# A change to a kernel

A Trainium2 kernel in Tile. Each change is traced through the code before it is run; then its result is given, and at the end why.

## The inputs

From the reference program:

~~~python
kernel_name = 'mk_adaln_d1_jaxref_r8_a389e4'
~~~

The reference program's inputs, by name, type and shape:

~~~text
L0_attn_x: float32 [16, 512, 128]
L0_attn_wq: float32 [128, 128]
L0_attn_bq: float32 [128]
L0_attn_wk: float32 [128, 128]
L0_attn_bk: float32 [128]
L0_attn_wv: float32 [128, 128]
L0_attn_bv: float32 [128]
L0_attn_wo: float32 [128, 128]
L0_attn_bo: float32 [128]
L0_ffn_gate_w: float32 [8, 128]
L0_ffn_w1: float32 [8, 128, 128]
L0_ffn_w2: float32 [8, 128, 128]
L0_ffn_w3: float32 [8, 128, 128]
L0_ffn_w1s: float32 [1, 128, 128]
L0_ffn_w2s: float32 [1, 128, 128]
L0_ffn_w3s: float32 [1, 128, 128]
L0_c: float32 [16, 128]
L0_wmod: float32 [128, 768]
~~~

## The kernel

This version passes the check below.

~~~python
import math
from contextlib import ExitStack
import numpy as np
import concourse.bass as bass
import concourse.tile as tile
from concourse import mybir
from concourse._compat import with_exitstack
F32 = mybir.dt.float32
BF16 = mybir.dt.bfloat16
I32 = mybir.dt.int32
AF = mybir.ActivationFunctionType
ALU = mybir.AluOpType
AX = mybir.AxisListType
PSUM = bass.MemoryType.PSUM
DRAM = bass.MemoryType.DRAM
P = 128
B, S, D = 16, 512, 128
H, DH, WINDOW = 16, 8, 32
E = 8
NT = S // P
QB = 64
NB = S // QB
QM = 32
KM = QM + 2 * WINDOW
U = 128
NU = S // U
G, J = 4, 4
SP = S + 2 * WINDOW
EPS = 1e-5
SCALE = DH ** -0.5
NEG = -1e30
GROUPS = (3, 3, 3, 3, 2)
SORTED = sum(GROUPS)
MAX_T = 4 * max(GROUPS)
QUAD = 4
def quads_of(nb):
    return -(-(2 * nb * NT + E - 1) // QUAD)
MAX_R = QUAD * quads_of(max(GROUPS))
@with_exitstack
def adaln_block(ctx: ExitStack, tc: tile.TileContext, x, wq, bq, wk, bk, wv, bv, wo, bo,
                gate_w, w1, w2, w3, w1s, w2s, w3s, c, wmod, k_wide, k_onehot, out):
    nc = tc.nc
    const = ctx.enter_context(tc.tile_pool(name="const", bufs=1))
    dram = ctx.enter_context(tc.tile_pool(name="dram", bufs=1, space=DRAM))
    x_p = ctx.enter_context(tc.tile_pool(name="x", bufs=6))
    wk_p = ctx.enter_context(tc.tile_pool(name="wk", bufs=3))
    def mm(o, lhsT, rhs, start=True, stop=True):
        nc.tensor.matmul(o, lhsT, rhs, start=start, stop=stop)
    small = const.tile([27, D], F32, name="small")
    nc.scalar.dma_start(out=small[0:16, :], in_=c)
    setup = ctx.enter_context(tc.tile_pool(name="setup", bufs=1))
    wmod_sb = wk_p.tile([P, QUAD, 3 * D], F32, tag="wg", name="wmod_sb", bufs=3).rearrange("p k c -> p (k c)")[:, 0 : 6 * D]
    nc.scalar.dma_start(out=wmod_sb, in_=wmod)
    n_first = 140
    wide_1 = const.tile([P, n_first], F32, name="wide_1")
    nc.sync.dma_start(out=wide_1, in_=k_wide[:, 0:n_first])
    ident = wide_1[:, 0:128]
    rank = wide_1[:, 128:136]
    head_of_row = wide_1[:, 136:140]
    xs = {}
    def load_x(b):
        if b < B:
            xs[b] = x_p.tile([P, NT, D], F32, tag="x", name=f"x{b}")
            nc.sync.dma_start(out=xs[b], in_=x[b].rearrange("(t p) d -> p t d", p=P))
    load_x(0)
    w_in_all = wk_p.tile([P, QUAD, D], F32, tag="xg", name="w_in", bufs=3)
    w_in = [w_in_all[:, n, :] for n in range(4)]
    nc.scalar.dma_start(out=w_in[0], in_=wq)
    nc.sync.dma_start(out=w_in[1], in_=wk)
    for n, v in enumerate((bq, bk)):
        nc.scalar.dma_start(out=small[24 + n : 25 + n, :], in_=v.unsqueeze(0))
    nc.sync.dma_start(out=small[16:24, :], in_=gate_w)
    nc.sync.dma_start(
        out=small[26:27, :].rearrange("o (n g c) -> o n g c", n=2, g=G),
        in_=bv.unsqueeze(0).rearrange("o (g n c) -> o n g c", n=2, g=G),
    )
    nc.sync.dma_start(out=w_in[2], in_=wv)
    packed = const.tile([P, k_onehot.shape[1]], BF16, name="packed")
    nc.sync.dma_start(out=packed, in_=k_onehot)
    ident_bf = packed[:, 0:128]
    query_of = packed[:, 128:256]
    band_m = packed[:, 256 : 256 + 3 * 4 * KM].rearrange("p (v i k) -> p v i k", v=3, i=4)
    n0 = 256 + 12 * KM
    band_w = packed[:, n0 : n0 + 2 * P].rearrange("p (h k) -> p h k", h=2)
    n0 += 2 * P
    add_w = packed[:, n0 : n0 + 3 * P].rearrange("p (v k) -> p v k", v=3)
    n0 += 3 * P
    pieces_0 = packed[:, n0 : n0 + 512]
    n0 += 512
    before = packed[:, n0 : n0 + P]
    n0 += P
    ones = packed[:, n0 : n0 + P]
    n0 += P
    onehot = packed[0 : 3 * E, n0 : n0 + E * P].rearrange("p (e k) -> p e k", e=E)
    load_x(1)
    wide_2 = const.tile([P, k_wide.shape[1] - n_first], F32, name="wide_2")
    nc.sync.dma_start(out=wide_2, in_=k_wide[:, n_first:])
    upto = wide_2[:, 0:64].rearrange("p (e k) -> p e k", e=E)
    count = wide_2[:, 64:192]
    full = wide_2[:, 192:208]
    load_x(2)
    nc.sync.dma_start(out=w_in[3], in_=wo)
    bo_rows = setup.tile([B, D], F32, name="bo_rows")
    nc.sync.dma_start(out=bo_rows, in_=bo.unsqueeze(0).to_broadcast([B, D]))
    ws_sb = const.tile([P, 3, D], F32, name="ws_sb")
    w1s_sb, w3s_sb, w2s_sb = (ws_sb[:, n, :] for n in range(3))
    experts = dram.tile([E, P, 3 * D], F32, name="experts")
    apart = const.tile([1, 1], F32, name="apart")
    zero = const.tile([P, D], F32, name="zero")
    neg_half = const.tile([P, NT], F32, name="neg_half")
    NPC = 5
    pieces_of = [const.tile([P, 4, G, 32], BF16, name=f"pieces{n}") for n in range(NPC)]
    NVO = 3
    v_own_of = [const.tile([P, 2, 4 * 8 * 32 + 16], F32, name=f"v_own{n}") for n in range(NVO)]
    smallT = const.tile([P, 27], F32, name="smallT")
    modT = const.tile([P, 6, B], F32, name="modT")
    wT = [const.tile([P, D], F32, name=f"wT{n}") for n in range(4)]
    wqT, wkT, wvT, woT = wT
    gate_wT = smallT[:, 16:24]
    bq_c, bk_c = (smallT[:, 24 + n : 25 + n] for n in range(2))
    mod_rows = dram.tile([B, 5, D], F32, name="mod_rows")
    def mod(m, b):
        return modT[:, m, b : b + 1]
    def rows_of(b, m0, m1, t):
        nc.sync.dma_start(
            out=t, in_=mod_rows[b : b + 1, m0:m1, :].rearrange("b m d -> b (m d)").to_broadcast([P, (m1 - m0) * D])
        )
    first_of = [sum(GROUPS[:g]) for g in range(len(GROUPS))] + list(range(SORTED, B))
    group_of = [g for g, nb in enumerate((*GROUPS, *[1] * (B - SORTED))) for _ in range(nb)]
    scores = [const.tile([P, nb * NT, E], F32, name=f"scores{g}") for g, nb in enumerate(GROUPS)]
    scores += [const.tile([P, NT, E], F32, name=f"scores_all{b}") for b in range(SORTED, B)]
    table = [dram.tile([MAX_R * P, D], F32, name=f"table{n}") for n in range(2)]
    result = [dram.tile([quads_of(nb) * QUAD * P, D], F32, name=f"result{g}") for g, nb in enumerate(GROUPS)]
    with ExitStack() as c1:
        act = c1.enter_context(tc.tile_pool(name="act", bufs=2))
        tiny = c1.enter_context(tc.tile_pool(name="tiny", bufs=4))
        ps_s = c1.enter_context(tc.tile_pool(name="ps_s", bufs=3, space=PSUM))
        ps_m = c1.enter_context(tc.tile_pool(name="ps_m", bufs=2, space=PSUM))
        def misc(name):
            return ps_m.tile([P, 512], F32, tag="m", name=name)
        def moments(b, name):
            stats = tiny.tile([P, NT, 6], F32, tag="stats", name=f"stats_{name}")
            mv = tiny.tile([P, NT, 2], F32, tag="mv", name=f"mv_{name}")
            for t in range(NT):
                nc.vector.bn_stats(stats[:, t, :], xs[b][:, t, :])
            for t in range(NT):
                nc.vector.bn_aggr(mv[:, t, :], stats[:, t, :])
            veps = tiny.tile([P, NT], F32, tag="veps", name=f"veps_{name}")
            rstd = tiny.tile([P, NT], F32, tag="rstd", name=f"rstd_{name}")
            shift = tiny.tile([P, NT], F32, tag="shift", name=f"shift_{name}")
            nc.gpsimd.tensor_scalar_add(veps, mv[:, :, 1], EPS)
            nc.gpsimd.tensor_tensor(rstd, veps, neg_half, ALU.pow)
            nc.gpsimd.tensor_scalar_mul(shift, mv[:, :, 0], -1.0)
            nc.gpsimd.tensor_tensor(shift, shift, rstd, ALU.mult)
            return rstd, shift
        def normalized(b, name, rstd, shift):
            xn = wk_p.tile([P, NT, D], F32, tag="xn", name=f"xn_{name}", bufs=1)
            for t in range(NT):
                nc.scalar.activation(
                    xn[:, t, :], xs[b][:, t, :], AF.Identity, bias=shift[:, t : t + 1], scale=rstd[:, t : t + 1]
                )
            return xn
        def transposed_to(ps, src):
            for t in range(NT):
                nc.tensor.transpose(ps[:, t * P : (t + 1) * P], src[:, t, :], ident)
        def padded(tag, b):
            t = act.tile([P, SP], F32, tag=tag, name=f"{tag}_{b}")
            nc.gpsimd.memset(t[:, 0:WINDOW], 0.0)
            nc.gpsimd.memset(t[:, SP - WINDOW : SP], 0.0)
            return t
        def turned_once(n, w):
            ps = misc(f"w_{n}")
            nc.tensor.transpose(ps[:, 0:D], w, ident)
            nc.vector.tensor_copy(wT[n], ps[:, 0:D])
        def modulated(m0, m1):
            ps = misc(f"mod_{m0}")
            for m in range(m0, m1):
                mm(ps[:, (m - m0) * B : (m - m0 + 1) * B], wmod_sb[:, m * D : (m + 1) * D], smallT[:, 0:B])
            nc.vector.tensor_copy(modT[:, m0:m1, :].rearrange("p m b -> p (m b)"), ps[:, 0 : (m1 - m0) * B])
        def before_first():
            half = setup.tile([B, D], F32, name="half")
            nc.scalar.activation(half, small[0:16, :], AF.Tanh, scale=0.5)
            turned_once(0, w_in[0])
            turned_once(1, w_in[1])
            nc.vector.scalar_tensor_tensor(half, half, 1.0, small[0:16, :], ALU.add, ALU.mult)
            nc.vector.tensor_scalar_mul(small[0:16, :], half, 0.5)
            ps = misc("small")
            nc.tensor.transpose(ps[:, 0:27], small, ident[0:27, 0:27])
            nc.vector.tensor_copy(smallT, ps[:, 0:27])
            modulated(0, 2)
            nc.vector.tensor_scalar_add(modT[:, 1, :], modT[:, 1, :], 1.0)
            turned_once(2, w_in[2])
        def zero_but_ones(t):
            nc.gpsimd.memset(t, 0.0)
            nc.gpsimd.memset(
                t[:, :, 0 : 4 * 8 * 32].rearrange("p s (m c) -> p s m c", c=32)[:, :, :, DH : DH + 1], 1.0
            )
        def operands():
            for t in v_own_of[:2]:
                zero_but_ones(t)
            for t in pieces_of[:2]:
                nc.gpsimd.tensor_copy(t.rearrange("p i g r -> p (i g r)"), pieces_0)
        def more_operands():
            for t in pieces_of[2:]:
                nc.gpsimd.tensor_copy(t.rearrange("p i g r -> p (i g r)"), pieces_0)
            zero_but_ones(v_own_of[2])
            nc.gpsimd.memset(zero, 0.0)
        def gate(t, shape, name):
            mag = setup.tile(shape, F32, name=f"mag_{name}")
            nc.vector.scalar_tensor_tensor(mag, t, -1.0, t, ALU.mult, ALU.max)
            nc.vector.tensor_scalar_max(mag, mag, 0.25)
            sign = setup.tile(shape, F32, name=f"sign_{name}")
            nc.vector.tensor_scalar(sign, t, 0.0, 2.0, ALU.is_ge, ALU.mult)
            nc.vector.scalar_tensor_tensor(t, sign, -1.0, mag, ALU.add, ALU.mult)
        def before_second():
            for n, w in enumerate((w1s, w3s, w2s)):
                nc.sync.dma_start(out=ws_sb[:, n, :], in_=w[0])
            ps = misc("rows")
            mm(ps[0:B, :], smallT[:, 0:B], wmod_sb[:, 2 * D : 6 * D])
            rows = wk_p.tile([P, QUAD, 3 * D], F32, tag="wg", name="setup_rows", bufs=3).rearrange("p k c -> p (k c)")[0:B, 0 : 5 * D]
            rows = rows.rearrange("b (m d) -> b m d", d=D)
            nc.vector.tensor_copy(rows[:, 0, :], ps[0:B, 0:D])
            nc.vector.tensor_copy(rows[:, 2:5, :].rearrange("p m d -> p (m d)"), ps[0:B, D : 4 * D])
            nc.vector.tensor_scalar_add(rows[:, 3, :], rows[:, 3, :], 1.0)
            for m in (0, 4):
                gate(rows[:, m, :], [B, D], f"rows{m}")
            yield
            wo_pairs = wk_p.tile([P, QUAD, D], F32, tag="xg", name="wo_pairs", bufs=3)[:, 0, :]
            nc.vector.tensor_copy(
                wo_pairs.rearrange("p (n g c) -> p n g c", n=2, g=G),
                w_in[3].rearrange("p (g n c) -> p n g c", n=2, g=G),
            )
            turned_once(3, wo_pairs)
            bv_c = setup.tile([P, B], F32, name="bv_c")
            nc.vector.tensor_copy(bv_c, smallT[:, 26:27].to_broadcast([P, B]))
            ps = misc("bo")
            mm(ps[0:B, 0:D], bv_c, wT[3])
            nc.vector.tensor_tensor(rows[:, 1, :], ps[0:B, 0:D], bo_rows, ALU.add)
            nc.vector.tensor_tensor(rows[:, 1, :], rows[:, 1, :], rows[:, 0, :], ALU.mult)
            nc.sync.dma_start(out=mod_rows[:, :, :], in_=rows)
            yield
            modulated(5, 6)
            gate(modT[:, 5, :], [P, B], "cols")
        def experts_and_zeros():
            for n, w in enumerate((w1, w3, w2)):
                nc.sync.dma_start(out=experts[:, :, n * D : (n + 1) * D], in_=w)
                yield
            for t in table:
                for n in range(0, MAX_R, 8):
                    nc.sync.dma_start(
                        out=t.rearrange("(r p) d -> p r d", p=P)[:, n : n + 8, :],
                        in_=zero.unsqueeze(1).to_broadcast([P, 8, D]),
                    )
                    yield
        class Batch:
            pass
        def project(b):
            m = made[b] = Batch()
            stat = moments(b, f"a{b}")
            yield
            xn = normalized(b, f"a{b}", *stat)
            yield
            m.hT = hT = padded("hT", b)
            ps = misc(f"xnT_{b}")
            transposed_to(ps, xn)
            nc.scalar.activation(hT[:, WINDOW : WINDOW + S], ps, AF.Identity, bias=mod(0, b), scale=mod(1, b))
            yield
            ps = misc(f"q_{b}")
            mm(ps, wqT, hT[:, WINDOW : WINDOW + S])
            qT = wk_p.tile([P, S], F32, tag="qT", name=f"qT_{b}", bufs=1)
            nc.scalar.activation(qT, ps, AF.Identity, bias=bq_c)
            m.q_own = act.tile([P, S // QM, J, QM], F32, tag="q_own", name=f"q_own_{b}")
            def separate(j):
                scaled = nc.vector.tensor_scalar_mul if b == 0 and j % 2 else nc.scalar.mul
                scaled(m.q_own[:, :, j, :], qT.rearrange("p (i q) -> p i q", q=QM), head_of_row[:, j : j + 1])
            yield
            separate(0)
            separate(1)
            yield
            ps = misc(f"k_{b}")
            mm(ps, wkT, hT[:, WINDOW : WINDOW + S])
            m.kT = kT = padded("kT", b)
            nc.scalar.activation(kT[:, WINDOW : WINDOW + S], ps, AF.Identity, bias=bk_c)
            separate(2)
            separate(3)
        def project_v(b):
            m = made[b]
            hT = m.hT
            m.v_own = []
            for half in range(2):
                ps = misc(f"v_{b}_{half}")
                for n in range(4):
                    i = half * 4 + n
                    mm(ps[:, n * D : (n + 1) * D], hT[:, i * QB : i * QB + P], wvT)
                t = v_own_of[(2 * b + half) % NVO]
                nc.scalar.copy(
                    t[:, :, 0 : 4 * 8 * 32].rearrange("p s (m c) -> p m s c", c=32)[:, :, :, 0:DH],
                    ps.rearrange("p (m s c) -> p m s c", s=2, c=DH),
                )
                m.v_own += [(t.rearrange("p s c -> p (s c)"), 8 * n) for n in range(4)]
                yield
        def edge(u):
            return 0 if u == 0 else 2 if u == NU - 1 else 1
        spare = []
        def score_banks(name):
            t = [ps_s.tile([P, 2, 512], F32, tag="s", name=f"{name}_{n}") for n in range(2)]
            return t, [t[g // 2][:, g % 2, :] for g in range(G)]
        def row_max(b, u, kT, q_own):
            neg = tiny.tile([P, 4, G], F32, tag="neg", name=f"neg_{b}_{u}")
            tiles, bank = score_banks(f"s_{b}_{u}")
            spare.append(tiles[1])
            for g in range(G):
                r = slice(32 * g, 32 * g + 32)
                mm(bank[g][:, 0 : 4 * KM], query_of[r], band_m[r, edge(u)].rearrange("p i k -> p (i k)"),
                   stop=False)
            for i in range(4):
                n = 4 * u + i
                for g in range(G):
                    r = slice(32 * g, 32 * g + 32)
                    mm(bank[g][:, i * KM : (i + 1) * KM], q_own[r, n].rearrange("p j q -> p (j q)"),
                       kT[r, n * QM : n * QM + KM], start=False, stop=i == 3)
            for n in range(2):
                nc.vector.tensor_reduce(
                    neg[:, :, 2 * n : 2 * n + 2].rearrange("p i g -> p g i"),
                    tiles[n][:, :, 0 : 4 * KM].rearrange("p g (i k) -> p g i k", i=4),
                    AX.X, ALU.max, negate=True,
                )
            pieces = pieces_of[(b * NU + u) % NPC]
            for n in range(3):
                nc.gpsimd.tensor_copy(pieces[:, :, :, n], neg)
                if n < 2:
                    nc.gpsimd.tensor_tensor(neg, neg, pieces[:, :, :, n], ALU.subtract)
            return pieces
        def shifts(b, u, pieces):
            ps = misc(f"neg_{b}_{u}")
            for i in range(4):
                mm(ps[:, i * P : (i + 1) * P], pieces[:, i].rearrange("p g r -> p (g r)"), ident_bf)
            sh = wk_p.tile([P, 512], BF16, tag="sh", name=f"sh_{b}_{u}")
            nc.scalar.copy(sh, ps)
            return sh
        def weights(b, u, kT, q_own, sh):
            tiles, bank = score_banks(f"t_{b}_{u}")
            rows = [slice(32 * g, 32 * g + 32) for g in range(G)]
            for h in range(2):
                for g in range(G):
                    mm(bank[g].rearrange("p (a h c) -> p a h c", a=2, h=2)[:, :, h, :],
                       band_w[rows[g], h, :], query_of[rows[g]].unsqueeze(1).to_broadcast([32, 2, P]),
                       start=h == 0, stop=False)
            for a in range(2):
                for g in range(G):
                    k0 = (2 * u + a) * QB
                    mm(bank[g][:, a * 256 : (a + 1) * 256], kT[rows[g], k0 : k0 + P],
                       q_own[rows[g], 4 * u + 2 * a : 4 * u + 2 * a + 2].rearrange("p h j q -> p (h j q)"),
                       start=False, stop=False)
            for g in range(G):
                mm(bank[g], add_w[rows[g], edge(u), :], sh[rows[g]], start=False)
            w = wk_p.tile([P, G, 512], F32, tag="w", name=f"w_{b}_{u}", bufs=2)
            def exp(n):
                nc.scalar.activation(w[:, 2 * n : 2 * n + 2, :], tiles[n], AF.Exp, scale=SCALE)
            exp(0)
            return w, lambda: exp(1)
        def average(b, u, w, v_own):
            t = spare.pop() if spare else ps_s.tile([P, 2, 512], F32, tag="s", name=f"o_{b}_{u}")
            spare.clear()
            w = w.rearrange("p g (a h j q) -> p g a h j q", a=2, h=2, j=J)
            for a in range(2):
                c = slice(4 * KM + a * QB, 4 * KM + (a + 1) * QB)
                v, m0 = v_own[2 * u + a]
                for s in range(2):
                    for n in range(2):
                        for g in range(G):
                            k0 = s * 4 * 8 * 32 + (m0 + 2 * g + n) * 32
                            mm(t[32 * g : 32 * g + 32, n, c], v[:, k0 : k0 + 32], w[:, g, a, :, 2 * n + s, :],
                               start=s == 0, stop=s == 1)
            raw = wk_p.tile([P, 2, U], F32, tag="raw", name=f"raw_{b}_{u}", bufs=2)
            nc.scalar.copy(raw, t[:, :, 4 * KM : 4 * KM + U])
            return raw
        def divide(b, u, raw, o):
            ps = misc(f"raw_{b}_{u}")
            for n in range(2):
                nc.tensor.transpose(ps[:, n * P : (n + 1) * P], raw[:, n, :], ident)
            both = ps[:, 0 : 2 * P].rearrange("p (k c) -> p k c", c=16)
            rec = tiny.tile([P, H], F32, tag="rec", name=f"rec_{b}_{u}", bufs=2)
            nc.vector.reciprocal(rec, both[:, :, DH])
            nc.vector.tensor_tensor(
                o[:, u, :].rearrange("p (k c) -> p k c", c=DH), both[:, :, 0:DH],
                rec.unsqueeze(2).to_broadcast([P, H, DH]), ALU.mult,
            )
        def load_rows(b):
            m = made[b]
            m.rows = wk_p.tile([P, 5, D], F32, tag="mb", name=f"mb_{b}", bufs=2)
            rows_of(b, 0, 5, m.rows.rearrange("p m d -> p (m d)"))
        def prepare(b):
            m = made[b]
            m.woT = wk_p.tile([P, D], F32, tag="wog", name=f"wog_{b}", bufs=2)
            nc.gpsimd.tensor_tensor(m.woT, woT, m.rows[:, 0, :], ALU.mult)
            nc.gpsimd.tensor_tensor(xs[b], xs[b], m.rows[:, 1, :].unsqueeze(1).to_broadcast([P, NT, D]), ALU.add)
        def finish(b):
            m = made[b]
            mb = m.rows[:, 2:5, :]
            ps = misc(f"oT_{b}")
            transposed_to(ps, m.o)
            oT = wk_p.tile([P, S], F32, tag="oT", name=f"oT_{b}", bufs=1)
            nc.scalar.copy(oT, ps)
            yield
            ps = misc(f"y_{b}")
            for t in range(NT):
                mm(ps[:, t * D : (t + 1) * D], oT[:, t * P : (t + 1) * P], m.woT)
            flat = xs[b].rearrange("p t d -> p (t d)")
            nc.vector.tensor_tensor(flat, ps, flat, ALU.add)
            stat = moments(b, f"f{b}")
            yield
            xn = normalized(b, f"f{b}", *stat)
            yield
            h2 = h2_of[b] = wk_p.tile([P, NT, D], F32, tag="h2", name=f"h2_{b}", bufs=4)
            for m, op in ((1, ALU.mult), (0, ALU.add)):
                nc.vector.tensor_tensor(h2, xn if m else h2, mb[:, m, :].unsqueeze(1).to_broadcast([P, NT, D]), op)
            yield
            ps = misc(f"h2T_{b}")
            transposed_to(ps, h2)
            h2T = h2T_of[b] = wk_p.tile([P, S], F32, tag="h2T", name=f"h2T_{b}", bufs=2)
            nc.scalar.copy(h2T, ps)
            yield
            ps = misc(f"lg_{b}")
            for t in range(NT):
                mm(ps[:, t * E : (t + 1) * E], h2T[:, t * P : (t + 1) * P], gate_wT)
            n = b - first_of[group_of[b]]
            nc.scalar.copy(
                scores[group_of[b]][:, n * NT : (n + 1) * NT, :].rearrange("p t e -> p (t e)"),
                ps[:, 0 : NT * E],
            )
            if b >= SORTED:
                routes[group_of[b]] = scores_of(b)
                return
            yield
            h = gated(f"sh_{b}", lambda o, w: mm(o, w, h2T), w1s_sb, w3s_sb)
            yield
            ps = misc(f"ys_{b}")
            for t in range(NT):
                mm(ps[:, t * D : (t + 1) * D], h[:, t * P : (t + 1) * P], w2s_sb)
            y = wk_p.tile([P, S], F32, tag="y", name=f"ysg_{b}", bufs=2)
            nc.vector.tensor_tensor(
                y.rearrange("p (t d) -> p t d", d=D), ps.rearrange("p (t d) -> p t d", d=D),
                mb[:, 2, :].unsqueeze(1).to_broadcast([P, NT, D]), ALU.mult,
            )
            nc.vector.tensor_tensor(flat, flat, y, ALU.add)
            nc.sync.dma_start(out=out[b].rearrange("(t p) d -> p t d", p=P), in_=xs[b])
            yield
        h2_of, h2T_of = {}, {}
        def gated(name, both, w_silu, w_mul):
            t = ps_s.tile([P, 2, 512], F32, tag="s", name=f"uv_{name}")
            both(t[:, 0, :], w_silu)
            both(t[:, 1, :], w_mul)
            a = wk_p.tile([P, 512], F32, tag="g", name=f"g_{name}", bufs=2)
            nc.scalar.activation(a, t[:, 0, :], AF.Tanh, scale=0.5)
            nc.vector.scalar_tensor_tensor(a, a, 1.0, t[:, 0, :], ALU.add, ALU.mult)
            h = wk_p.tile([P, 512], F32, tag="h", name=f"h_{name}", bufs=2)
            nc.vector.scalar_tensor_tensor(h, a, 0.5, t[:, 1, :], ALU.mult, ALU.mult)
            return h
        def choices(new, sc, n, top, one):
            def bc(t):
                return t.unsqueeze(2).to_broadcast([P, n, E])
            def best(p, k):
                m = top[:, k, :]
                nc.vector.tensor_reduce(m, p, AX.X, ALU.max)
                eq = new("r_eq", ["n", E])
                nc.vector.tensor_tensor(eq, p, bc(m), ALU.is_equal)
                nc.vector.tensor_tensor(eq, eq, rank.unsqueeze(1).to_broadcast([P, n, E]), ALU.mult)
                first = new("r_first", ["n"])
                nc.vector.tensor_reduce(first, eq, AX.X, ALU.max)
                one.append(new(f"r_one{k}", ["n", E]))
                nc.vector.tensor_tensor(one[k], eq, bc(first), ALU.is_equal)
            m = new("r_m", ["n"])
            nc.vector.tensor_reduce(m, sc, AX.X, ALU.max)
            nc.vector.tensor_tensor(sc, sc, bc(m), ALU.subtract)
            yield
            nc.scalar.activation(sc, sc, AF.Exp)
            yield
            tot = new("r_tot", ["n"])
            nc.vector.tensor_reduce(tot, sc, AX.X, ALU.add)
            nc.vector.reciprocal(tot, tot)
            nc.vector.tensor_tensor(sc, sc, bc(tot), ALU.mult)
            best(sc, 0)
            yield
            rest = new("r_rest", ["n", E])
            nc.vector.scalar_tensor_tensor(rest, one[0], -2.0, sc, ALU.mult, ALU.add)
            best(rest, 1)
        def maker(n, nr, g):
            def new(tag, shape, dtype=F32, bufs=1):
                most = math.prod({"n": MAX_T, "r": MAX_R}.get(k, k) for k in shape)
                shape = [{"n": n, "r": nr}.get(k, k) for k in shape]
                t = tiny.tile([P, most], dtype, tag=tag, name=f"{tag}_{g}", bufs=bufs)[:, 0 : math.prod(shape)]
                if len(shape) == 1:
                    return t
                names = "abc"[: len(shape)]
                return t.rearrange(
                    f"p ({' '.join(names)}) -> p {' '.join(names)}", **{x: k for x, k in zip(names[1:], shape[1:])}
                )
            return new
        scores_T = {}
        def scores_of(b):
            sc = scores[group_of[b]]
            new = maker(NT, 1, group_of[b])
            one = []
            yield from choices(new, sc, NT, new("r_top", [2, "n"], bufs=3), one)
            nc.vector.tensor_tensor(one[0], one[0], one[1], ALU.add)
            nc.vector.tensor_tensor(sc, sc, one[0], ALU.mult)
            p = tiny.tile([P, NT, 3, E], BF16, tag="r_pieces", name=f"r_pieces_{b}", bufs=2)
            for k in range(3):
                nc.vector.tensor_copy(p[:, :, k, :], sc)
                if k < 2:
                    nc.vector.tensor_tensor(sc, sc, p[:, :, k, :], ALU.subtract)
            yield
            ps = misc(f"scT_{b}")
            for t in range(NT):
                mm(ps[0 : 3 * E, t * P : (t + 1) * P], p[:, t].rearrange("p k e -> p (k e)"), ident_bf)
            sT = tiny.tile([3 * E, S], BF16, tag="scT", name=f"scT_{b}", bufs=2)
            nc.scalar.copy(sT, ps[0 : 3 * E, :])
            yield
            scores_T[b] = sT
        def route(g):
            nb, b0 = GROUPS[g], first_of[g]
            n, nr, n_e = nb * NT, quads_of(nb) * QUAD, 4 * nb
            sc = scores[g]
            new = maker(n, nr, g)
            r = sorts[g] = Batch()
            r.top = new("r_top", [2, "n"], bufs=3)
            one = []
            yield from choices(new, sc, n, r.top, one)
            mk = new("r_mk", ["n", E], BF16)
            nc.vector.tensor_tensor(mk, one[0], one[1], ALU.add)
            cnt = new("r_cnt", [E])
            nc.vector.tensor_reduce(cnt, mk.rearrange("p n e -> p e n"), AX.X, ALU.add)
            cnt_b = new("r_cntb", [E], BF16)
            nc.vector.tensor_copy(cnt_b, cnt)
            yield
            yield
            ps = misc(f"rk_{g}")
            mm(ps[:, 0 : n * E], before, mk.rearrange("p n e -> p (n e)"), stop=n == 1)
            for k in range(1, n):
                mm(ps[:, k * E : n * E], ones, mk[:, 0 : n - k].rearrange("p n e -> p (n e)"), start=False, stop=k == n - 1)
            mm(ps[:, 256 : 256 + E], ones, cnt_b)
            cmp_ = new("r_cmp", [E, 16])[:, :, 0:n_e]
            nc.vector.tensor_tensor(
                cmp_, ps[:, 256 : 256 + E].unsqueeze(2).to_broadcast([P, E, n_e]),
                full[:, 0:n_e].unsqueeze(1).to_broadcast([P, E, n_e]), ALU.is_gt,
            )
            tiles = new("r_tiles", [E])
            nc.vector.tensor_reduce(tiles, cmp_, AX.X, ALU.add)
            sq = new("r_sq", [E, E])
            nc.vector.tensor_tensor(sq, upto, tiles.unsqueeze(1).to_broadcast([P, E, E]), ALU.mult)
            ends = new("r_ends", [E])
            nc.vector.tensor_reduce(ends, sq, AX.X, ALU.add)
            start = new("r_start", [E])
            nc.vector.tensor_tensor(start, ends, tiles, ALU.subtract)
            slot = new("r_slot", ["n", E])
            nc.vector.scalar_tensor_tensor(
                slot, start.unsqueeze(1).to_broadcast([P, n, E]), float(P),
                ps[:, 0 : n * E].rearrange("p (n e) -> p n e", e=E), ALU.mult, ALU.add,
            )
            yield
            pos = new("r_pos", [2, "n"])
            for k in range(2):
                nc.vector.tensor_tensor(one[k], one[k], slot, ALU.mult)
                nc.vector.tensor_reduce(pos[:, k, :], one[k], AX.X, ALU.add)
            r.pos = new("r_posi", [2, "n"], I32, bufs=5)
            nc.vector.tensor_copy(r.pos, pos)
            past = new("r_past", ["r", E - 1])
            nc.vector.tensor_tensor(
                past, ends[:, 0 : E - 1].unsqueeze(1).to_broadcast([P, nr, E - 1]),
                count[:, 0:nr].unsqueeze(2).to_broadcast([P, nr, E - 1]), ALU.is_le,
            )
            expert = new("r_expert", ["r"])
            nc.vector.tensor_reduce(expert, past, AX.X, ALU.add)
            r.expert = new("r_experti", ["r"], I32, bufs=3)
            nc.vector.tensor_copy(r.expert, expert)
            scatters.append(scatter(g))
            yield
        def scatter(g):
            r = sorts[g]
            r.stored = []
            def scaled_rows(b, k):
                rows = wk_p.tile([P, NT, D], F32, tag="rows", name=f"rows_{b}_{k}", bufs=2)
                n0 = (b - first_of[g]) * NT
                nc.vector.tensor_tensor(
                    rows, h2_of[b], r.top[:, k, n0 : n0 + NT].unsqueeze(2).to_broadcast([P, NT, D]), ALU.mult
                )
                return rows
            todo = [(b, k) for b in range(first_of[g], first_of[g] + GROUPS[g]) for k in range(2)]
            ahead = scaled_rows(*todo[0])
            yield
            for i, (b, k) in enumerate(todo):
                rows, n0 = ahead, (b - first_of[g]) * NT
                for t in range(NT):
                    while t % 2 == 0 and not two_free():
                        yield
                    nc.gpsimd.memset(apart, 0.0)
                    stored = nc.gpsimd.indirect_dma_start(
                        out=table[g % 2][:, :],
                        out_offset=bass.IndirectOffsetOnAxis(ap=r.pos[:, k, n0 + t : n0 + t + 1], axis=0),
                        in_=rows[:, t, :], in_offset=None,
                    ).ins
                    tc.declare_no_dep(stored, group=f"stored{g}", reason="other rows")
                    tc.add_to_no_dep_group(f"stored{g}", stored)
                    r.stored.append(stored)
                if i + 1 < len(todo):
                    ahead = scaled_rows(*todo[i + 1])
            yield
        sorts, scatters = {}, []
        n_places, window = [0], []
        def two_free():
            if not window:
                return False
            raw = window.pop()
            if raw is not None:
                nc.gpsimd.tensor_copy(apart, raw[0:1, 0, 0:1])
            return True
        def fetch_rows(g, q):
            r = sorts[g]
            x = wk_p.tile([P, QUAD, D], F32, tag="xg", name=f"xg_{g}_{q}", bufs=3)
            load = nc.sync.dma_start(
                out=x, in_=table[g % 2].rearrange("(t p) d -> p t d", p=P)[:, q * QUAD : (q + 1) * QUAD, :]
            ).ins
            for stored in r.stored:
                tc.add_manual_dep(
                    load, stored.name,
                    mybir.DependencyInfo(mybir.DependencyClass.Sync, mybir.DependencyReason.DATA), reason="rows",
                )
            return x
        def fetch_weights(g, q):
            w = wk_p.tile([P, QUAD, 3 * D], F32, tag="wg", name=f"wg_{g}_{q}", bufs=3)
            for k in range(QUAD):
                s = q * QUAD + k
                e = nc.sync.value_load(sorts[g].expert[0:1, s : s + 1], min_val=0, max_val=E - 1)
                nc.sync.dma_start(out=w[:, k, :], in_=experts[bass.ds(e, 1)].rearrange("e p c -> p (e c)"))
            return w
        def turned(g, q, x):
            ps = misc(f"xT_{g}_{q}")
            transposed_to(ps, x)
            xT = wk_p.tile([P, 512], F32, tag="xT", name=f"xT_{g}_{q}", bufs=2)
            nc.scalar.copy(xT, ps)
            return xT
        def hidden(g, q, xT, w):
            def both(o, n):
                for k in range(QUAD):
                    mm(o[:, k * P : (k + 1) * P], w[:, k, n * D : (n + 1) * D], xT[:, k * P : (k + 1) * P])
            return gated(f"{g}_{q}", both, 0, 1)
        def outcome(g, q, h, w):
            ps = misc(f"ye_{g}_{q}")
            for k in range(QUAD):
                mm(ps[:, k * D : (k + 1) * D], h[:, k * P : (k + 1) * P], w[:, k, 2 * D : 3 * D])
            y = wk_p.tile([P, QUAD, D], F32, tag="ye", name=f"ye_{g}_{q}", bufs=2)
            nc.scalar.copy(y.rearrange("p k d -> p (k d)"), ps)
            nc.scalar.dma_start(
                out=result[g].rearrange("(t p) d -> p t d", p=P)[:, q * QUAD : (q + 1) * QUAD, :], in_=y
            )
        def combined(g, b):
            r = sorts[g]
            ys = []
            for k in range(2):
                y = None
                for t in range(NT):
                    while t % 2 == 0 and not two_free():
                        yield
                    if y is None:
                        y = wk_p.tile([P, NT, D], F32, tag="yg", name=f"yg_{b}_{k}", bufs=4)
                    s = (b - first_of[g]) * NT + t
                    nc.gpsimd.indirect_dma_start(
                        out=y[:, t, :], out_offset=None, in_=result[g][:, :],
                        in_offset=bass.IndirectOffsetOnAxis(ap=r.pos[:, k, s : s + 1], axis=0),
                    )
                ys.append(y)
            gb = wk_p.tile([P, D], F32, tag="gb", name=f"gb_{b}", bufs=2)
            rows_of(b, 4, 5, gb)
            xb = wk_p.tile([P, NT, D], F32, tag="xb", name=f"xb_{b}", bufs=2)
            x_dram = out[b].rearrange("(t p) d -> p t d", p=P)
            nc.sync.dma_start(out=xb, in_=x_dram)
            yield
            yield
            yield
            nc.vector.tensor_tensor(ys[0], ys[0], ys[1], ALU.add)
            nc.vector.tensor_tensor(ys[0], ys[0], gb.unsqueeze(1).to_broadcast([P, NT, D]), ALU.mult)
            nc.vector.tensor_tensor(xb, ys[0], xb, ALU.add)
            yield
            yield
            nc.sync.dma_start(out=x_dram, in_=xb)
        def combine(g):
            active, todo, n = [], list(range(first_of[g], first_of[g] + GROUPS[g])), 0
            while active or todo:
                if todo and n % 4 == 0:
                    active.append(combined(g, todo.pop(0)))
                n += 1
                active = [a for a in active if next(a, 0) is None]
                yield
        def scaled(b, e):
            if e == E:
                return h2T_of[b]
            ps = misc(f"b_{b}_{e}")
            mm(ps, onehot[:, e, :], scores_T[b])
            xe = wk_p.tile([P, S], F32, tag="rows", name=f"xe_{b}_{e}", bufs=2)
            nc.vector.tensor_tensor(xe, ps, h2T_of[b], ALU.mult)
            return xe
        def matrices(e):
            if e == E:
                return w1s_sb, w3s_sb, w2s_sb
            return [every[e // 4][:, e % 4, n * D : (n + 1) * D] for n in range(3)]
        def load_every(n):
            w = wk_p.tile([P, G, 512], F32, tag="w", name=f"every{n}", bufs=2)
            nc.sync.dma_start(out=w[:, :, 0 : 3 * D], in_=experts[4 * n : 4 * n + 4].rearrange("e p c -> p e c"))
            every.append(w)
        def added(b, e, h):
            mm(sums[b % 2], matrices(e)[2], h, start=e == E, stop=e == E - 1)
        def stored(b):
            y = wk_p.tile([P, S], F32, tag="y", name=f"ya_{b}", bufs=2)
            nc.scalar.mul(y, sums[b % 2], mod(5, b))
            yield
            ps = misc(f"yaT_{b}")
            for t in range(NT):
                nc.tensor.transpose(ps[:, t * P : (t + 1) * P], y[:, t * P : (t + 1) * P], ident)
            flat = xs[b].rearrange("p t d -> p (t d)")
            nc.vector.tensor_tensor(flat, ps, flat, ALU.add)
            nc.sync.dma_start(out=out[b].rearrange("(t p) d -> p t d", p=P), in_=xs[b])
        every, sums = [], []
        FETCH = 2
        stream = [(g, q) for g, nb in enumerate(GROUPS) for q in range(quads_of(nb))]
        fetched, in_a, in_b, combines = [], [], [], []
        n_fetched, n_done, n_sorted = [0], [0], [0]
        def fetch_some():
            while n_fetched[0] < len(stream) and len(fetched) < FETCH:
                g, q = stream[n_fetched[0]]
                if g >= n_sorted[0]:
                    return
                fetched.append((g, q, fetch_rows(g, q), fetch_weights(g, q), n_places[0]))
                n_fetched[0] += 1
        def beat_c():
            if in_b and n_places[0] - in_b[0][4] >= 2:
                g, q, h, w, _ = in_b.pop(0)
                outcome(g, q, h, w)
                n_done[0] += 1
                if q == quads_of(GROUPS[g]) - 1:
                    combines.append(combine(g))
        def beat_b():
            if in_a and n_places[0] - in_a[0][4] >= 3:
                g, q, xT, w, _ = in_a.pop(0)
                in_b.append((g, q, hidden(g, q, xT, w), w, n_places[0]))
        def beat_a():
            if fetched and n_places[0] - fetched[0][4] >= 6:
                g, q, x, w, _ = fetched.pop(0)
                in_a.append((g, q, turned(g, q, x), w, n_places[0]))
        def combining():
            while combines:
                if next(combines[0], 0) is None:
                    return
                combines.pop(0)
        def routing():
            for g, r in list(routes.items()):
                if next(r, 0) is None and g < len(GROUPS):
                    return
        def scattering():
            if scatters and next(scatters[0], 0) is not None:
                scatters.pop(0)
                n_sorted[0] += 1
        raw_of = []
        AHEAD = 3
        steps = [(b, u) for b in range(B) for u in range(NU)]
        made, maxima = {}, {}
        projects, values, finishes, routes = {}, {}, {}, {}
        def projecting(b):
            if b < B:
                if b not in projects:
                    projects[b] = project(b)
                    values[b] = project_v(b)
                next(projects[b], None)
        def projecting_v(b):
            if b < B:
                next(values[b], None)
        def finishing(b):
            if 0 <= b < B and b in finishes:
                next(finishes[b], None)
        def finished(b):
            if 0 <= b < SORTED and group_of[b] not in routes and b == first_of[group_of[b]] + GROUPS[group_of[b]] - 1:
                routes[group_of[b]] = route(group_of[b])
        places = {
            (0, 0): [lambda b: load_x(b + 3), lambda b: b or projecting(2)],
            (0, 1): [lambda b: late(beat_b, b), lambda b: finishing(b - 2)],
            (0, 2): [lambda b: late(beat_a, b), lambda b: finishing(b - 1), lambda b: projecting(b + 2)],
            (0, 3): [lambda b: late(beat_c, b), lambda b: finishing(b - 1)],
            (1, 0): [lambda b: projecting(b + 2)],
            (1, 1): [lambda b: beat_b()],
            (1, 2): [lambda b: beat_a(), lambda b: finishing(b - 2)],
            (1, 3): [lambda b: beat_c(), lambda b: b and load_rows(b), lambda b: finishing(b - 1),
                     lambda b: finishing(b - 1)],
            (2, 0): [lambda b: projecting_v(b + 1)],
            (2, 1): [lambda b: beat_b(), lambda b: finishing(b - 1)],
            (2, 2): [lambda b: beat_a(), lambda b: finishing(b - 1), lambda b: finished(b - 1)],
            (2, 3): [lambda b: beat_c(), lambda b: b or load_rows(b), lambda b: projecting(b + 2)],
            (3, 0): [lambda b: projecting_v(b + 1), lambda b: projecting(b + 2)],
            (3, 1): [lambda b: beat_b(), lambda b: prepare(b)],
            (3, 2): [lambda b: beat_a(), lambda b: projecting(b + 2)],
            (3, 3): [lambda b: beat_c(), lambda b: projecting(b + 3)],
        }
        def late(beat, b):
            if b >= B - 3:
                beat()
        def between(b, u, n):
            for f in places.get((u, n), []):
                f(b)
            if n != 1 or b == B - 1:
                routing()
            if n == 0 and raw_of:
                window[:] = [None, raw_of[-1]]
                scattering()
                combining()
                window.clear()
            elif n == 3:
                combining()
            n_places[0] += 1
            fetch_some()
        def look_ahead(n):
            if n < len(steps):
                b, u = steps[n]
                maxima[b, u] = row_max(b, u, made[b].kT, made[b].q_own)
        def transposed(n):
            if n < len(steps):
                maxima[steps[n]] = shifts(*steps[n], maxima[steps[n]])
        def divided(step, raw):
            b, u = step[0:2]
            divide(b, u, raw, made[b].o)
            if u == NU - 1:
                finishes[b] = finish(b)
        with tc.manual_schedule():
            nc.gpsimd.memset(neg_half, -0.5)
            projecting(0)
            before_first()
            operands()
            for _ in range(5):
                projecting(0)
            look_ahead(0)
            projecting(1)
            projecting_v(0)
            projecting_v(0)
            look_ahead(1)
            projecting(1)
            more_operands()
            transposed(0)
            projecting(1)
            look_ahead(2)
            projecting(1)
            once = before_second()
            copies = experts_and_zeros()
            spare.clear()
            pending = None
            for n, (b, u) in enumerate(steps):
                m = made[b]
                if u == 0:
                    m.o = act.tile([P, NT, D], F32, tag="o", name=f"o_{b}")
                w, other_half = weights(b, u, m.kT, m.q_own, maxima.pop((b, u)))
                if pending is not None:
                    raw = average(*pending)
                    raw_of[:] = [raw]
                transposed(n + 1)
                other_half()
                between(b, u, 0)
                if n == 0:
                    projecting(1)
                between(b, u, 1)
                if n == 0:
                    projecting(1)
                if pending is not None:
                    divided(pending, raw)
                look_ahead(n + AHEAD)
                between(b, u, 2)
                if n < 3:
                    next(once, None)
                next(copies, None)
                between(b, u, 3)
                pending = (b, u, w, m.v_own)
            beat_c()
            beat_b()
            divided(pending, average(*pending))
            for n in range(2):
                load_every(n)
            units = [(b, e) for b in range(SORTED, B) for e in (E, *range(E))]
            t = ps_s.tile([P, 2, 512], F32, tag="s", name="sums")
            sums += [t[:, n, :] for n in range(2)]
            x_next = h_last = None
            stores = []
            def tick():
                for b in range(B - 3, B):
                    finishing(b)
                routing()
                window[:] = [None, None]
                scattering()
                combining()
                window.clear()
                n_places[0] += 2
                fetch_some()
            while units or x_next or h_last or stores or len(stream) > n_done[0] or combines:
                tick()
                beat_a()
                stores = [r for r in stores if next(r, 0) is None]
                x_now, x_next = x_next, None
                if units and units[0][0] in h2T_of and (units[0][1] == E or units[0][0] in scores_T):
                    x_next = (*units[0], scaled(*units.pop(0)))
                beat_b()
                h_now = None
                if x_now:
                    b, e, xe = x_now
                    h_now = b, e, gated(f"all_{b}_{e}", lambda o, n: mm(o, matrices(e)[n], xe), 0, 1)
                tick()
                beat_c()
                if h_last:
                    added(*h_last)
                    if h_last[1] == E - 1:
                        stores.append(stored(h_last[0]))
                h_last = h_now
            assert n_done[0] == len(stream) and not combines
def _constants():
    import ml_dtypes
    p = np.arange(P)
    head_of_row = (p[:, None] % 32) // DH == np.arange(J)
    rank = np.broadcast_to(8.0 - np.arange(E), (P, E))
    wide = np.concatenate(
        [
            np.eye(P),
            rank,
            head_of_row,
            np.broadcast_to(np.tril(np.ones((E, E))).reshape(1, -1), (P, E * E)),
            np.broadcast_to(np.arange(P), (P, P)),
            np.broadcast_to(np.arange(16) * P, (P, 16)),
        ],
        1,
    ).astype(np.float32)
    query_of = p[:, None] % 32 == p % 32
    q, k = p[:, None] % 32, np.arange(KM)
    near = (k >= q) & (k <= q + 2 * WINDOW)
    band_m = np.broadcast_to(near[:, None, None, :], (P, 3, 4, KM)).copy()
    band_m[:, 0, 0] &= k >= WINDOW
    band_m[:, 2, 3] &= k < QM + WINDOW
    q, k = np.arange(QB)[:, None], p
    near = (k >= q) & (k <= q + 2 * WINDOW)
    band_w = np.tile(np.where(near, 0.0, NEG).reshape(2, 32, P).transpose(1, 0, 2), (G, 1, 1))
    add_w = np.zeros((G, 32, 3, P))
    add_w[:, 0:3] = 1.0
    add_w[:, 3, 0] = np.where(k < WINDOW, NEG, 0.0)
    add_w[:, 4, 2] = np.where(k >= P - WINDOW, NEG, 0.0)
    pieces_0 = np.zeros((P, 4, G, 32))
    pieces_0[:, 0:2, :, 3] = 1.0
    pieces_0[:, 2:4, :, 4] = 1.0
    onehot = np.zeros((P, E, P))
    onehot[: 3 * E] = np.tile(np.eye(E), (3, 1))[:, :, None]
    packed = np.concatenate(
        [
            np.eye(P),
            query_of,
            np.where(band_m, 0.0, NEG).reshape(P, -1),
            band_w.reshape(P, -1),
            add_w.reshape(P, -1),
            pieces_0.reshape(P, -1),
            np.triu(np.ones((P, P)), 1),
            np.ones((P, P)),
            onehot.reshape(P, -1),
        ],
        1,
    ).astype(ml_dtypes.bfloat16)
    return np.ascontiguousarray(wide), np.ascontiguousarray(packed)
_INS = ["L0_attn_x", "L0_attn_wq", "L0_attn_bq", "L0_attn_wk", "L0_attn_bk", "L0_attn_wv",
        "L0_attn_bv", "L0_attn_wo", "L0_attn_bo", "L0_ffn_gate_w", "L0_ffn_w1", "L0_ffn_w2",
        "L0_ffn_w3", "L0_ffn_w1s", "L0_ffn_w2s", "L0_ffn_w3s", "L0_c", "L0_wmod"]
def kernel(**inputs):
    import concourse.bacc as _bacc
    from concourse.bass_utils import run_bass_kernel_spmd as _run
    nc = _bacc.Bacc("TRN2", target_bir_lowering=False, num_devices=1)
    arrays, args = {}, []
    given = [(n, inputs[n]) for n in _INS]
    given += zip(("k_wide", "k_onehot"), _constants())
    for name, a in given:
        a = np.ascontiguousarray(a)
        arrays[f"in_{name}_dram"] = a
        args.append(
            nc.dram_tensor(f"in_{name}_dram", a.shape, mybir.dt.from_np(a.dtype), kind="ExternalInput").ap()
        )
    args.append(nc.dram_tensor("out_0_dram", (B, S, D), F32, kind="ExternalOutput").ap())
    with tile.TileContext(nc) as tc:
        adaln_block(tc, *args)
    r = _run(nc, [arrays], core_ids=[0])
    return r.results[0]["out_0_dram"]
~~~

## The check

Each version is built for the chip and then run in the instruction-level simulator with its race detector on. The run must end, and the outputs must be finite and agree with the reference within bounds. A version can fail by a data race, a semaphore race, a deadlock, NaN or inf, wrong values, a read of memory that it has not written, or a refusal by the build. The simulator fills memory that was never written with NaN and refuses most reads of bytes that still belong to an earlier tile. Tile gives a tile its slot at its first write; tiles of one tag take their slots in the order in which the code first writes them, while other ready work may be reordered; a deadlock over slots is found when the kernel is built. The race detector takes semaphore waits and drains, with what follows from them, as order. Queue order serves between TensorE's matmuls and transposes, except in the row-tile case below; on another engine it does not order a compute instruction's write after an earlier compute instruction's read, whatever the distance. It also counts as data races, when nothing orders them, two engines on one PSUM bank and 32-partition quadrant, reads included; two matmuls from different row tiles of one tiling mode into one bank and quadrant; and two Pool instructions in which different Q7 cores both read or both write the same 16 partitions, the cores being counted from each operand's start partition. A wait on an engine's compute instruction covers its earlier compute instructions. Most reads of SBUF or PSUM bytes last written under another tensor's name are refused, padding included.

## Change 1, to the kernel above

~~~diff
--- before.py
+++ after.py
@@ -684,14 +684,13 @@
             yield
             yield
             nc.sync.dma_start(out=x_dram, in_=xb)
-        def combine(g):
-            active, todo, n = [], list(range(first_of[g], first_of[g] + GROUPS[g])), 0
-            while active or todo:
-                if todo and n % 4 == 0:
-                    active.append(combined(g, todo.pop(0)))
-                n += 1
-                active = [a for a in active if next(a, 0) is None]
-                yield
+        waiting, active, calls = [], [], [0]
+        def combining():
+            if waiting and calls[0] >= 4:
+                active.append(combined(*waiting.pop(0)))
+                calls[0] = 0
+            calls[0] += 1
+            active[:] = [a for a in active if next(a, 0) is None]
         def scaled(b, e):
             if e == E:
                 return h2T_of[b]
@@ -723,7 +722,7 @@
         every, sums = [], []
         FETCH = 2
         stream = [(g, q) for g, nb in enumerate(GROUPS) for q in range(quads_of(nb))]
-        fetched, in_a, in_b, combines = [], [], [], []
+        fetched, in_a, in_b = [], [], []
         n_fetched, n_done, n_sorted = [0], [0], [0]
         def fetch_some():
             while n_fetched[0] < len(stream) and len(fetched) < FETCH:
@@ -738,7 +737,7 @@
                 outcome(g, q, h, w)
                 n_done[0] += 1
                 if q == quads_of(GROUPS[g]) - 1:
-                    combines.append(combine(g))
+                    waiting.extend((g, b) for b in range(first_of[g], first_of[g] + GROUPS[g]))
         def beat_b():
             if in_a and n_places[0] - in_a[0][4] >= 3:
                 g, q, xT, w, _ = in_a.pop(0)
@@ -747,11 +746,6 @@
             if fetched and n_places[0] - fetched[0][4] >= 6:
                 g, q, x, w, _ = fetched.pop(0)
                 in_a.append((g, q, turned(g, q, x), w, n_places[0]))
-        def combining():
-            while combines:
-                if next(combines[0], 0) is None:
-                    return
-                combines.pop(0)
         def routing():
             for g, r in list(routes.items()):
                 if next(r, 0) is None and g < len(GROUPS):
@@ -895,7 +889,7 @@
                 window.clear()
                 n_places[0] += 2
                 fetch_some()
-            while units or x_next or h_last or stores or len(stream) > n_done[0] or combines:
+            while units or x_next or h_last or stores or len(stream) > n_done[0] or waiting or active:
                 tick()
                 beat_a()
                 stores = [r for r in stores if next(r, 0) is None]
@@ -914,7 +908,7 @@
                     if h_last[1] == E - 1:
                         stores.append(stored(h_last[0]))
                 h_last = h_now
-            assert n_done[0] == len(stream) and not combines
+            assert n_done[0] == len(stream)
 def _constants():
     import ml_dtypes
     p = np.arange(P)
~~~

### Trace

1. The hunks.
 - `combine(g)` goes. Lists `waiting`, `active`, `calls` and a new `combining()` replace it. Touched: when `combined` runs, so tags yg (bufs=4), gb (2), xb (2), `result[g]`, `out`.
 - `combines` is dropped from the list line.
 - `beat_c` now extends `waiting` with the group's batches.
 - The old `combining()` goes.
 - The tail loop condition and the assertion are adapted.

2. Names. `combining` is called from `between` and `tick`, both after the new definition. `waiting`, `active` and `calls` are changed in place. No `combines` remains. The loop condition includes `active`, so every batch is finished. Closed.

3. What did the removed code enforce? Old `combining` ran only `combines[0]`, so one group's batches all stored before the next group's first began, and within a group starts were 4 calls apart. The new code starts from a common queue 4 calls apart, whether or not earlier batches have been able to gather. Gathering needs `two_free()`, which pops `window`; `scattering()` is called first and may empty it. Can a backlog form that then drains faster than the buffers allow?

4. One `combined` by calls. Each pop admits two gathers, so a batch needs 4 pops, and an open window holds 2. When the second gather call ends (call f), gb and xb are first written, and it yields. f+1 and f+2 yield again; f+3 does the three vector operations; f+4 yields; f+5 issues `nc.sync.dma_start(out=x_dram, in_=xb)`. So an xb slot is held from f to f+5.

5. Drain rate in the main loop. Windows open only at n=0, while combining is called at n=0 and n=3. A batch gathers over 4 calls, so successive f are at least 4 apart. A third batch writes xb at f+8, after the first store at f+5. In the tail, `tick()` opens `[None, None]` on every call, so backlogged batches have f only 2 apart: the third at f+4, before the first store at f+5. The danger is exactly three backlogged batches in the tail.

6. When do scatters hold the window? `finished` creates route(g) at batch L+1, u=2, n=2, L being the group's last batch. Seven `next` calls later the scatter is appended. For groups of three, its first `next` comes at L+2,u1 (no pops), six consuming calls run from L+2,u2 to L+3,u3, and it ends at L+4,u0. For g0..g3 the ends are b6, b9, b12, b15, all u0.

7. Stream timing. g0 has 8 quads. It is fetched at b6u0n0 with place 1 recorded; at u1n2 the difference is 5, below 6, so `beat_a` first takes at b6u2, then b6u3, then three per batch, ending b8u3. The last `beat_c` is b9u1n3. g1 likewise ends at b12u1n3. g2 starts at b12u2; from b13 `late` adds u0 beats, so its last `beat_a` is b14u1 and its last `beat_c` b14u2n3.

8. New starts. g0's batches 0 and 1 gather at b9u2..b10u1; batch 2 waits out g2's scatter and gathers at b12u0,u1. g1's batch 3 starts at b12u1n3 and gathers b12u2,u3; batch 4 gathers b13u0,u1; batch 5 is started at b13u1n3 but waits out g3's scatter (b13u2..b14u3) and gathers b15u0 and b15u1. It stores at b15u3n3. All f are at least 4 calls apart, so xb holds so far.

9. g2's batches 6, 7, 8 enter `waiting` at b14u2n3. `calls[0]` is well past 4, so batch 6 starts there, batch 7 four calls later at b15u0n3, batch 8 at b15u2n3. None has gathered: batch 5 uses b15u0 and b15u1, being earlier in `active`.

10. g4's scatter. Its route is created at b14u2n2; b15 routes at every n, so the append falls on b15u0n1. First `next` at b15u1n0. Four entries consume b15u2, b15u3, tick 1 and tick 2. Tick 3 ends the generator without a pop. So at tick 3 batches 6, 7 and 8 are all active, ungathered, with an open window on each tick.

11. Tail, by tick:
 - 3, 4: batch 6 gathers, xb_6 written at 4.
 - 5, 6: batch 7 gathers, xb_7 at 6.
 - 7: batch 6 computes (f+3), then batch 8 writes yg.
 - 8: batch 6 merely yields; batch 8 finishes gathering and issues the load of xb_8.
 - 9: batch 6 issues its store from xb_6.

12. The tags at those ticks. yg: batch 8's first tile is the fifth live one and takes a slot of yg_6_0 or yg_6_1, both last read at tick 7 by batch 6, which comes earlier in `active`; closed. yg_8_1 at tick 8 takes the other one; closed. gb_8 takes gb_6, read at tick 7; closed. xb_8 needs the slot of xb_6, whose last reader is the store at tick 9.

13. Does anything let that store go first? Both are `nc.sync.dma_start` inside `with tc.manual_schedule()`. The load is written first and needs the slot; the slot's release needs the store, written later on the same issuing queue. In the written order the load waits for an instruction behind it. The printed lines do not show how far `manual_schedule` permits reordering; its name and the hand-placed yields point to written order. The old code could not reach this: batches 6..8 started only after g1 drained, spaced by 4 calls with the last scatter over.

14. Other places. `result[g]` is one buffer per group, and `r_posi` has 5 buffers, so overlapping groups do not share them. `out[b]` was stored by `finish` long before. No data race is visible from the overlap.

15. Weighing: the only fault is the third xb tile asked for while two are held, with the freeing store behind the waiting load. It follows from Python counts and so does not depend on run timing. The forecast is a slot deadlock, found when the kernel is built; the remaining doubt is whether the scheduler can bring the store forward.

Verdict before the run: it deadlocks (chance of passing: 14 in 100).

### Result

The version deadlocked.

~~~text
DeadlockException: Deadlock detected!
Tile xb_8_12333 (needed by I-12334, InstDMACopy from kernel.py::677) is waiting for a slot of tag 'xb' of pool 'wk' (bufs=2); all of that tag's slots are held by xb_6_12071, xb_7_12202.
If the tiles on a line above must be live at the same time, raise bufs= for their tag or give some of them another tag.
  line 978, in kernel: with tile.TileContext(nc) as tc:
~~~

## Trying a fix

Steps 11 to 13 found this: xb_8 (I-12334) lacks an xb slot, since bufs=2 are held by xb_6_12071 and xb_7_12202. Batch 6's freeing store is written later. The start test `calls[0] >= 4` needs a bound of two active batches, which costs no memory.

~~~diff
--- before.py
+++ after.py
@@ -687,5 +687,5 @@
         waiting, active, calls = [], [], [0]
         def combining():
-            if waiting and calls[0] >= 4:
+            if waiting and calls[0] >= 4 and len(active) < 2:
                 active.append(combined(*waiting.pop(0)))
                 calls[0] = 0
~~~

A batch leaves `active` only once its store is written, so at most two xb, two gb and four yg tiles are live, matching bufs. Recounted, batch 6 stores at tick 9 and batch 8 starts at tick 10, writing xb_8 at tick 11. The common queue across groups stays. Starts come later, but the tail loop drains `waiting` and `active`. The remaining risk is a second fault in the new interleaving that the deadlock hid; none is visible. Chance of passing: 88 in 100.

The patched version passed the check.

The passing run confirms that the limit of two active batches removes the slot deadlock, and it shows no second fault behind it; the patched version was not run on a chip. The patch cures the fault. It gives up starting a third batch beside two unfinished ones, even when those wait to gather. Groups may still overlap. A third xb slot is another place to mend, not tested here.

## Why change 1 failed

A tile takes its slot at its first write, and the slot's release waits for the tile's last reader. In the written order that the scheduler kept here, a third first write therefore needs the first tile's store written before it.

Before the change, `combine(g)` kept the next group's batches from starting until the group before it had drained. A scatter could still hold up the batches of one group, but batches 6, 7 and 8 began only in the tail, with every scatter over, and so gathered 4 calls apart.

On a chip. The build stops while the instructions are being ordered, so no program exists and nothing reaches a chip.

The trace in hindsight. Step 13 decided it, on the counts of steps 5 and 11. The ends in step 6 hold on a recount: L+4,u0 gives b6, b9, b12 and b15 for g0 to g3.

Step 13's doubt, whether the scheduler could bring the store forward, is settled: it did not. The doubt rested on the name `manual_schedule`, whose rules are not printed. The tick numbers of steps 10 and 11 are not shown by the message, which confirms only the tiles. The pass of the patched version agrees with the count of live tiles, but confirms no tick number either.

To carry over. When generators that hold pool tiles are restarted from a shared counter instead of one group at a time, count the tiles live at once after a stall, at the fastest drain rate, against `bufs`; under a fixed order, where the freeing instruction is on the same issuing queue as the first write of the tile that needs its slot, it must be written before that first write.
